# A change to a kernel

A Trainium2 kernel in raw Bass. Each change is traced through the code before it is run; then its result is given, and at the end why.

## The inputs

The reference program's inputs, by name, type and shape:

~~~text
x: float32 [8, 256, 256]
ctx_1024: float32 [8, 256, 256]
mask_Bx1xSxS2_ik1: int32 [8, 1, 256, 256]
mask_BxS2_bf1: bool [8, 256]
L0_xattn_Wq: float32 [256, 256]
L0_xattn_bq: float32 [256]
L0_xattn_Wk: float32 [256, 256]
L0_xattn_bk: float32 [256]
L0_xattn_Wv: float32 [256, 256]
L0_xattn_bv: float32 [256]
L0_xattn_Wo: float32 [256, 256]
L0_xattn_bo: float32 [256]
L0_ffn_router_w: float32 [256, 8]
L0_ffn_router_b: float32 [8]
L0_ffn_we_gate: float32 [8, 256, 256]
L0_ffn_we_up: float32 [8, 256, 256]
L0_ffn_we_down: float32 [8, 256, 256]
L1_xattn_Wq: float32 [256, 256]
L1_xattn_bq: float32 [256]
L1_xattn_Wkv: float32 [256, 512]
L1_xattn_bkv: float32 [512]
L1_xattn_Wp: float32 [256, 256]
L1_xattn_bp: float32 [256]
L1_ffn_Wr: float32 [256, 8]
L1_ffn_W1: float32 [8, 256, 1024]
L1_ffn_W2: float32 [8, 1024, 256]
~~~

## The kernel

This version passes the check below. Parts that the changes do not touch are left out, as marked.

~~~python
from contextlib import ExitStack
import numpy as np
import concourse.bass as bass
from concourse import mybir
ALU = mybir.AluOpType
ACT = mybir.ActivationFunctionType
AX_X = mybir.AxisListType.X
F32 = mybir.dt.float32
F32R = mybir.dt.float32r
BF16 = mybir.dt.bfloat16
I32 = mybir.dt.int32
U32 = mybir.dt.uint32
U8 = mybir.dt.uint8
P = 128
B, S, D = 8, 256, 256
H, HD = 16, 16
C = D // P
RB = 4
QC = S // P
T = B * S // P
RBLOCKS = T // RB
RT_CREDIT = 4
G = 4
HG = H // G
UNITS = G * QC
MAXU = H // 2 * QC
NE = 8
BLK = 512
CAP = int(1.25 * B * S / NE)
FF = 1024
TERM = 3
ROW_MASK = 6 * HD
ROW_MAX = ROW_MASK + 1
ROWS = ROW_MAX + TERM
NEG = -float(np.float32(1e20).view(np.uint32) >> 16 << 16 and np.array([int(np.float32(1e20).view(np.uint32)) & 0xFFFF0000], np.uint32).view(np.float32)[0])
EPS = 1e-5
TWO_ONES = float(np.array([0x3F803F80], np.uint32).view(np.float32)[0])
SCALE = (1.0 / D ** 0.5, 1.0 / HD ** 0.5)
SKIP = 1 << 20
ST_CREDIT, PV_CREDIT, O_CREDIT = 2, 4, 1
class Batch:
    def __init__(self, pair, offset):
        self.pair, self.offset = pair, offset
        self.p = offset % 2
        self.use = pair + offset // 2
        self.n = pair * 2 + offset
        self.tile = None
    def plus(self, k):
        return Batch(self.pair, self.offset + k)
def build(nc, x, ctx_t, mask, mask_t, valid, attn, l0, l1, out):
    stack = ExitStack()
    with stack:
        def sb(name, shape, dt=F32):
            return stack.enter_context(nc.sbuf_tensor(name, shape, dt))
        def sem(name):
            return stack.enter_context(nc.semaphore(name))
        def dram(name, shape, dt):
            return nc.dram_tensor(name, shape, dt, kind="Internal").ap()
        q_parts = dram("q_parts", (2 * B, TERM, D, S), BF16)
        k_parts = dram("k_parts", (2 * B, TERM, D, S), BF16)
        m_parts = dram("m_parts", (2 * B, TERM, H, S), BF16)
        slots_in = dram("slots_in", (NE * CAP, D), F32)
        slots_out = dram("slots_out", (NE * CAP, D), F32)
# ... lines 64 to 78 left out
        ident = sb("ident", [P, P])
        ident16 = sb("ident16", [P, P], BF16)
        below = sb("below", [P, P], BF16)
        ones16 = sb("ones16", [P, P], BF16)
        iota8 = sb("iota8", [P, NE])
        w0_size = 3 * C * D
        with ExitStack() as first:
            def fsb(name, shape, dt=F32):
                return first.enter_context(nc.sbuf_tensor(name, shape, dt))
            w0_part = [[fsb(f"w0_{k}{n}", [P, w0_size], F32R) for n in range(2)] for k in range(2)]
            w0_raw = fsb("w0_raw", [P, w0_size])
            fsb("w0_rest", [P, 2 * 2 * C * FF - 5 * w0_size])
            xnT_part = [fsb(f"xnT_{n}", [P, C, B * S], F32R) for n in range(2)]
            silu = fsb("silu", [P, 2, BLK])
            h0 = fsb("h0", [P, C, BLK])
            h0_high = fsb("h0_high", [P, 2, C, BLK], F32R)
            fsb("h0_rest", [P, 2 * C * BLK])
            h0_part = [h0_high, fsb("h0_low", [P, 2, C, BLK], F32R)]
        ring = sb("ring", [P, 2, 2 * C * FF])
        qk = sb("qk", [P, 2, 2, H, S], BF16)
        prob = sb("prob", [P, 4, HG, S])
        xn_all = sb("xn_all", [P, T, D])
        ctxv = sb("ctxv", [P, C, S])
        mean_var = sb("mean_var", [P, T, 2])
        rstd = sb("rstd", [P, T])
        root = sb("root", [P, 3, T])
        xn = sb("xn", [P, 2, QC, D])
        xnT = sb("xnT", [P, C, S])
        kf = sb("kf", [P, C, S])
        kr = sb("kr", [P, C, S])
        ks = sb("ks", [P, TERM, C, S], BF16)
        qf = sb("qf", [P, C, S])
        qr = sb("qr", [P, C, S])
        qs = sb("qs", [P, TERM, C, S], BF16)
        mask_i = sb("mask_i", [P, 2, QC, S], I32)
        neg_row = mask_i[0:1, :, :, :].rearrange("p a c s -> p (a c s)").bitcast(BF16)
        mask_q = sb("mask_q", [P, 2, QC, S], BF16)
        mask_k = sb("mask_k", [P, 2, QC, S], BF16)
        mx = sb("mx", [P, QC, H])
        m_rest = sb("m_rest", [P, QC, H])
        m_split = sb("m_split", [P, QC, TERM, H], BF16)
        m_T = sb("m_T", [TERM * H, S], BF16)
        v = sb("v", [P, 2, QC, H, 2 * HD])
        oT = sb("oT", [P, S // 32, 32])
        o_inv = sb("o_inv", [P, S // 32])
        o_norm = sb("o_norm", [P, S // 32, 32])
        osb = sb("osb", [P, G // 2, S])
        big = qk[:, :, :, :, :].rearrange("p a b h s -> p (a b h s)").bitcast(F32)
        big_k = big.rearrange("p (a b n) -> p a b n", a=2, b=2)[:, :, 1, :]
        hT = big[:, 0:FF // P * CAP].rearrange("p (f s) -> p f s", f=FF // P)
        eT = big[:, 2560:2560 + 2 * C * CAP].rearrange("p (r c s) -> p r c s", r=2, c=C)
        erow = big[:, 3840:3840 + 2 * 3 * D].rearrange("p (r a d) -> p r a d", r=2, a=3)
        eo = big[:, 5376:5376 + 2 * 3 * D].rearrange("p (r a d) -> p r a d", r=2, a=3)
        pr = prob[:, :, :, :].rearrange("p a h s -> p (a h s)")
        got = pr[:, 0:8 * D].rearrange("p (r d) -> p r d", r=8)
        fin = pr[:, 8 * D:16 * D].rearrange("p (r d) -> p r d", r=8)
        rn = pr[:, 0:2 * RB * D].rearrange("p (r t d) -> p r t d", r=2, t=RB)
        rnT = pr[:, 2 * RB * D:4 * RB * D].rearrange("p (r t c s) -> p r t c s", r=2, t=RB, c=C)
        lg = qr[:, :, :].rearrange("p c s -> p (c s)")[:, 0:T * NE].rearrange("p (t e) -> p t e", t=T)
        small = [a[:, :, :].rearrange("p c s -> p (c s)") for a in (kf, kr)]
        table = T * NE
        lgb = small[0][:, 0:table].rearrange("p (t e) -> p t e", t=T)
        top = small[0][:, table:2 * table].rearrange("p (t e) -> p t e", t=T)
        top_i = small[0][:, 2 * table:3 * table].bitcast(U32).rearrange("p (t e) -> p t e", t=T)
        mv_all = small[1][:, 3 * table:3 * table + 2 * T].rearrange("p (t k) -> p t k", t=T)
        rstd_all = small[1][:, 3 * table + 2 * T:3 * table + 3 * T]
# ... lines 145 to 155 left out
        ps = [stack.enter_context(nc.psum_tensor(f"ps{i}", [P, 512], F32)) for i in range(8)]
        misc, pv_bank = ps[7], ps[6]
        mps = [ps[4], ps[5]]
        o_bank = ps[4]
        names = """ones_again settled const_pool ident_done zeros_set bias_added router_bias_in ctx_in0 ctx_in x_in0 x_in ffn_bias_in valid_in
 qk_ones
# ... lines 162 to 182 left out
        block = stack.enter_context(nc.Block())
        def wait(eng, name, value):
            if not isinstance(value, int) or value > 0:
                eng.wait_ge(s[name] if isinstance(name, str) else name, value)
        def settle(eng):
            eng.sem_inc(s["settled"], 1)
        def qk_value(b, layer):
            return b.use * 96 + 96 if layer == 0 else (b.use - B // 2) * 112 + 96 * (B // 2) + 112
        def load_weights(eng, i, stage):
            done = weights_in[i][stage]
            if stage == 0:
                for w, name in ((wk, "wk"), (wq, "wq"), (wv, "wv")):
                    eng.dma_start(w[i][:, :, :], attn[i][name].rearrange("(c p) n -> p c n", p=P)).then_inc(done, 16)
                for w, name in ((bk, "bk"), (bq, "bq")):
                    eng.dma_start(w[i][:, :], attn[i][name].rearrange("(c p) -> p c", p=P),
                                  allow_slow_non_contiguous=True).then_inc(done, 16)
                eng.dma_start(bv[i][:, :], attn[i]["bv"].rearrange("(o n) -> o n", o=1).broadcast_to([P, D])).then_inc(done, 16)
            else:
                eng.dma_start(wo[i][:, :, :], attn[i]["wo"].rearrange("(g p) n -> p g n", p=P)).then_inc(done, 16)
                eng.dma_start(bo[i][:, :], attn[i]["bo"].rearrange("(o n) -> o n", o=1).broadcast_to([P, D])).then_inc(done, 16)
                eng.dma_start(wr[i][:, :, :], (l0, l1)[i]["wr"].rearrange("(c p) n -> p c n", p=P)).then_inc(done, 16)
        def batches(eng, layer, prologue, iteration):
            prologue(layer)
            base = layer * B // 2
            with eng.Fori(0, (B - 2) // 2) as i:
                for k in range(2):
                    iteration(layer, Batch(i + base, k), i * 2 + k, True, True)
            iteration(layer, Batch(base, B - 2), B - 2, True, False)
            iteration(layer, Batch(base, B - 1), B - 1, False, False)
        @block.sync
        def _(sp):
# ... lines 214 to 220 left out
            def load_mask_q(b, at):
                wait(sp, "mask_q_ready", b.n)
                sp.dma_start(mask_i[:, 0, :, :], mask[at].rearrange("(c p) k -> p c k", p=P)).then_inc(s["mask_in"], 16)
            def load_mask_k(b, at):
                wait(sp, "mask_k_ready", b.n)
                sp.dma_start(mask_i[:, 1, :, :], mask_t[at].rearrange("(c p) q -> p c q", p=P)).then_inc(s["mask_t_in"], 16)
            def write_parts(b):
                sp.wait_ge(s["ks_pool"], b.n * 2 + 2)
                sp.dma_start(k_parts[b.n].rearrange("t (c p) s -> p t c s", p=P), ks[:, :, :, :]).then_inc(s["k_written"], 16)
                sp.wait_ge(s["qs_pool"], b.n * 2 + 2)
                sp.dma_start(q_parts[b.n].rearrange("t (c p) s -> p t c s", p=P), qs[:, :, :, :]).then_inc(s["q_written"], 16)
            def load_half(b, at, layer, half):
                sp.wait_ge(s["k_written"], b.n * 16 + 16)
                sp.wait_ge(s["q_written"], b.n * 16 + 16)
                settle(sp)
                wait(sp, "st_ready", b.n * UNITS - 2 * UNITS + (half + 1) * UNITS // 2)
                heads = slice(half * H // 2, (half + 1) * H // 2)
                for side, parts in ((0, q_parts), (1, k_parts)):
# ... lines 239 to 242 left out
                if layer == 1:
                    row = neg_row[0:1, bass.ds(at * S, S)]
                    sp.dma_start(qk[ROW_MASK:ROW_MASK + 1, b.p, 1, heads, :],
                                 row.rearrange("o (a s) -> o a s", a=1).broadcast_to([1, H // 2, S])).then_inc(qk_loaded[b.p][half], 16)
            def prologue(layer):
                base = layer * B // 2
# ... lines 249 to 263 left out
                for half in range(2):
                    load_half(b1, 1, layer, half)
            def iteration(layer, b, at, more, prep):
                if layer == 0 and prep:
                    load_mask_q(b.plus(2), at + 2)
                if layer == 0 and more:
                    load_mask_k(b.plus(1), at + 1)
                if prep:
                    write_parts(b.plus(2))
                if prep:
                    for half in range(2):
                        load_half(b.plus(2), at + 2, layer, half)
            batches(sp, 0, prologue, iteration)
            if STOP == 1: return
            sp.dma_start(br[:, :], l0["br"].rearrange("(o n) -> o n", o=1).broadcast_to([P, NE])).then_inc(s["router_bias_in"], 16)
            gate_v = l0["gate"].rearrange("e (c p) f -> e p c f", p=P)
            up_v = l0["up"].rearrange("e (c p) f -> e p c f", p=P)
# ... lines 281 to 285 left out
            for stage in range(2):
                load_weights(sp, 1, stage)
            sp.dma_start(key_ok[:, :], valid.rearrange("(o b) s -> o (b s)", o=1).broadcast_to([P, B * S])).then_inc(s["valid_in"], 16)
            sp.dma_start(ok_row[:, :], valid.rearrange("(o b) s -> o (b s)", o=1)).then_inc(s["valid_in"], 16)
            sp.wait_ge(s["zeros_set"], 1)
            sp.dma_start(slots_in.rearrange("(a p) d -> p a d", p=P), xn_all[:, 0:1, :].broadcast_to([P, NE * CAP // P, D])).then_inc(s["slots_zero"], 16)
            batches(sp, 1, prologue, iteration)
            w1_v = l1["w1"].rearrange("e (c p) f -> e p c f", p=P)
# ... lines 294 to 310 left out
        def _(pool):
# ... lines 312 to 321 left out
            pool.wait_ge(s["ident_done"], 3)
            pool.memset(big[ROW_MASK:P, :], TWO_ONES).then_inc(s["qk_ones"], 1)
            pool.wait_ge(s["qk_ones"], 1)
            pool.memset(big_k[ROW_MASK:ROW_MASK + 1, :, :], 0.0).then_inc(s["qk_ones"], 1)
            pool.wait_ge(s["qk_ones"], 2)
            pool.iota(iota8[:, :], pattern=[[1, NE]], base=0, channel_multiplier=0,
                      allow_small_or_imprecise_dtypes=True).then_inc(s["ident_done"], 1)
            def inverse_root(chain, start, root, mean_var, rstd):
                var, y, t = root[:, 0, :], root[:, 1, :], root[:, 2, :]
                settle(pool)
                pool.tensor_scalar(var, mean_var[:, :, 1], EPS, None, ALU.add).then_inc(chain, 1)
                pool.wait_ge(chain, start + 1)
                settle(pool)
                pool.tensor_scalar(y.bitcast(I32), var.bitcast(I32), -0.5, float(0x5F3759DF), ALU.mult, ALU.add).then_inc(chain, 1)
                for k in range(ROOT_NEWTON):
                    pool.wait_ge(chain, start + 2 + 4 * k)
# ... lines 338 to 341 left out
                    settle(pool)
                    pool.tensor_scalar(t, t, -0.5, 1.5, ALU.mult, ALU.add).then_inc(chain, 1)
                    pool.wait_ge(chain, start + 5 + 4 * k)
                    to = rstd[:, :] if k == ROOT_NEWTON - 1 else y
                    pool.tensor_tensor(to, y, t, ALU.mult).then_inc(chain, 1)
            def inv_std(layer, a, z):
                pool.wait_ge(s["ln"], (layer * T + z) * 2)
                inverse_root(s["rstd_ready"], (layer * 2 + (a > 0)) * ROOT_STEPS, root[:, :, a:z], mean_var[:, a:z, :], rstd[:, a:z])
            def k_rest(b):
                pool.wait_ge(s["ks_act"], b.n * 2 + 1)
                pool.tensor_tensor(kr[:, :, :], kf[:, :, :], ks[:, 2, :, :], ALU.subtract).then_inc(s["ks_pool"], 1)
                pool.wait_ge(s["ks_act"], b.n * 2 + 2)
                pool.tensor_tensor(ks[:, 0, :, :], kr[:, :, :], ks[:, 1, :, :], ALU.subtract).then_inc(s["ks_pool"], 1)
            def q_rest(b):
                pool.wait_ge(s["qs_act"], b.n * 2 + 1)
                pool.tensor_tensor(qr[:, :, :], qf[:, :, :], qs[:, 0, :, :], ALU.subtract).then_inc(s["qs_pool"], 1)
                pool.wait_ge(s["qs_act"], b.n * 2 + 2)
                pool.tensor_tensor(qs[:, 2, :, :], qr[:, :, :], qs[:, 1, :, :], ALU.subtract).then_inc(s["qs_pool"], 1)
            def copy_ctx(b, at):
                wait(pool, "v_psum", b.n)
                pool.tensor_copy(ctxv[:, :, :], ctxT[:, :, bass.ds(at * S, S)]).then_inc(s["ctxv_ready"], 1)
            def add_bias(b, at, layer):
                pool.wait_ge(s["xn_ready"], b.n * 2 + 2)
                settle(pool)
                xv = xs[:, bass.ds(at * QC, QC), :]
                pool.tensor_tensor(xv, xv, bo[layer][:, :].rearrange("p (o d) -> p o d", o=1).broadcast_to([P, QC, D]), ALU.add).then_inc(s["bias_added"], 1)
            def mask_for_q(b):
                pool.wait_ge(s["mask_in"], b.n * 16 + 16)
                wait(pool, "mx_done", b.n * MAXU - MAXU)
                settle(pool)
                pool.tensor_scalar(mask_q[:, b.p, :, :], mask_i[:, 0, :, :], 0.0, NEG, ALU.is_equal, ALU.mult).then_inc(s["mask_q_ready"], 1)
            def mask_for_k(b):
                pool.wait_ge(s["mask_t_in"], b.n * 16 + 16)
                wait(pool, "st_ready", b.n * UNITS - UNITS + 1)
                settle(pool)
                pool.tensor_scalar(mask_k[:, b.p, :, :], mask_i[:, 1, :, :], 0.0, NEG, ALU.is_equal, ALU.mult).then_inc(s["mask_k_ready"], 1)
            def prologue(layer):
                base = layer * B // 2
                if layer == 1:
                    pool.wait_ge(s["acc_done"], FFN0_ACC)
                    pool.memset(big[ROW_MASK:P, :], TWO_ONES).then_inc(s["ones_again"], 1)
                    pool.wait_ge(s["ones_again"], 1)
                b0, b1 = Batch(base, 0), Batch(base, 1)
# ... lines 385 to 399 left out
                if layer == 0:
                    pool.wait_ge(s["ctx_in"], 16)
            def iteration(layer, b, at, more, prep):
                if prep:
                    k_rest(b.plus(2))
                if prep:
                    q_rest(b.plus(2))
                add_bias(b, at, layer)
                if more:
                    copy_ctx(b.plus(1), at + 1)
                if layer == 0 and more:
                    mask_for_k(b.plus(1))
                if layer == 0 and prep:
                    mask_for_q(b.plus(2))
            def route_std(layer):
                pool.wait_ge(s["rt_ln"], (layer + 1) * T)
                inverse_root(s["rt_rstd"], layer * ROOT_STEPS, root_all, mv_all, rstd_all)
# ... lines 417 to 421 left out
            def w0_low(e, k, j):
                part = slice(j * C * D, (j + 1) * C * D)
                pool.wait_ge(s["w0_high"], e * 3 + j + 1)
                pool.tensor_tensor(w0_part[k][1][:, part], w0_raw[:, part], w0_part[k][0][:, part], ALU.subtract).then_inc(s["w0_low"], 1)
            def expert0(i, k, more):
                e = i * 2 + k
                for blk in range(T // 4):
                    for f in range(C):
                        pool.wait_ge(s["h_high"], (e * 4 + blk) * C + f + 1)
                        pool.tensor_tensor(h0_part[1][:, blk % 2, f, :], h0[:, f, :], h0_part[0][:, blk % 2, f, :], ALU.subtract).then_inc(s["h_low"], 1)
                    if more and blk > 0:
                        w0_low(e + 1, 1 - k, blk - 1)
# ... lines 434 to 446 left out
            for t in range(T):
                pool.indirect_dma_start(slots_in[:, :], bass.IndirectOffsetOnAxis(ap=slot[:, 0, t:t + 1], axis=0),
                                        xn_all[:, t, :], None, bounds_check=NE * CAP - 1, oob_is_err=False).then_inc(s["scattered"], 16)
            for k in range(2):
                pool.wait_ge(eo_stored[k], 32 * (NE // 2) + HID_CREDIT)
# ... lines 452 to 457 left out
        def _(act):
# ... lines 459 to 466 left out
            def write_max(b):
                act.wait_ge(s["mT_ready"], b.n + 1)
                settle(act)
                act.dma_start(m_parts[b.n].rearrange("t h s -> (t h) s"), m_T[:, :]).then_inc(s["m_written"], 16)
            def load_max(b):
                act.wait_ge(s["m_written"], b.n * 16 + 16)
                settle(act)
                wait(act, "st_ready", b.n * UNITS - UNITS + 1)
                settle(act)
                act.dma_start(qk[ROW_MAX:ROWS, b.p, 0, :, :],
                             m_parts[b.n]).then_inc(m_loaded[b.p], 16)
            def k_high(b):
                act.wait_ge(s["kf_ready"], b.n * 2 + 2)
                wait(act, "k_written", b.n * 16)
                act.activation(ks[:, 2, :, :], kf[:, :, :], ACT.Copy).then_inc(s["ks_act"], 1)
            def k_mid(b):
                act.wait_ge(s["ks_pool"], b.n * 2 + 1)
                act.activation(ks[:, 1, :, :], kr[:, :, :], ACT.Copy).then_inc(s["ks_act"], 1)
            def q_evac(b, layer):
                act.wait_ge(s["q_psum"], b.n + 1)
                wait(act, "qs_pool", b.n * 2)
                for c in range(C):
                    act.activation(qf[:, c, :], misc[:, c * S:(c + 1) * S], ACT.Identity, bias=bq[layer][:, c:c + 1]).then_inc(s["qf_ready"], 1)
            def q_high(b):
                act.wait_ge(s["qf_ready"], b.n * 2 + 2)
                wait(act, "q_written", b.n * 16)
                act.activation(qs[:, 0, :, :], qf[:, :, :], ACT.Copy).then_inc(s["qs_act"], 1)
            def q_mid(b):
                act.wait_ge(s["qs_pool"], b.n * 2 + 1)
                act.activation(qs[:, 1, :, :], qr[:, :, :], ACT.Copy).then_inc(s["qs_act"], 1)
            def xnT_evac(b):
                act.wait_ge(s["xnT_psum"], b.n + 1)
                wait(act, "q_psum", b.n)
                act.activation(xnT[:, :, :], misc[:, :].rearrange("p (c s) -> p c s", c=C), ACT.Copy).then_inc(s["xnT_ready"], 1)
            def exp(b, u, layer):
                unit = b.n * UNITS + u
                act.wait_ge(s["st_ready"], unit + 1)
                act.wait_ge(s["pv_done"], unit - 3 + PV_CREDIT)
                for half in range(2):
                    ins = act.activation(prob[:, u % 4, 2 * half:2 * half + 2, :],
                                         ps[2 * (u % 2) + half][:, :].rearrange("p (h s) -> p h s", h=2), ACT.Exp, scale=SCALE[layer])
                ins.then_inc(s["exp_done"], 1)
            def prologue(layer):
# ... lines 510 to 520 left out
                load_max(Batch(layer * B // 2, 0))
            def iteration(layer, b, at, more, prep):
                b2 = b.plus(2)
                exp(b, 0, layer)
# ... lines 525 to 576 left out
            def rows_evac(k, e):
                act.wait_ge(s["eT_psum"], e + 1)
                for c in range(C):
                    ins = act.activation(eT[:, k, c, :], ps[c][:, 0:CAP], ACT.Copy)
                ins.then_inc(s["eT_done"], 1)
            def expert(i, k, more):
                e = i * 2 + k
                for f in range(0, FF // P, 2):
# ... lines 585 to 598 left out
            with act.Fori(0, NE // 2 - 1) as i:
                for k in range(2):
                    expert(i, k, True)
            expert(NE // 2 - 1, 0, True)
            expert(NE // 2 - 1, 1, False)
        @block.tensor
        def _(pe):
            def k_proj(b, at, layer):
                wait(pe, "v_ready", b.n - 1)
                for m in range(C):
                    for c in range(C):
                        ins = pe.matmul(misc[:, m * S:(m + 1) * S], wk[layer][:, c, m * P:(m + 1) * P],
                                        ctxT[:, c, bass.ds(at * S, S)], start=(c == 0), stop=(c == C - 1), skip_group_check=True)
                ins.then_inc(s["k_psum"], 1)
            def xn_transpose(b):
                pe.wait_ge(s["xn_ready"], b.n * 2 + 2)
                pe.wait_ge(s["kf_ready"], b.n * 2 + 2)
                for c in range(C):
                    for t in range(QC):
                        ins = pe.transpose(misc[:, c * S + t * P:c * S + (t + 1) * P], xn[:, b.p, t, c * P:(c + 1) * P], ident[:, :])
                ins.then_inc(s["xnT_psum"], 1)
            def q_proj(b, layer):
                pe.wait_ge(s["xnT_ready"], b.n + 1)
                for m in range(C):
                    for c in range(C):
                        ins = pe.matmul(misc[:, m * S:(m + 1) * S], wq[layer][:, c, m * P:(m + 1) * P],
                                        xnT[:, c, :], start=(c == 0), stop=(c == C - 1), skip_group_check=True)
                ins.then_inc(s["q_psum"], 1)
            def v_proj(b, layer):
                pe.wait_ge(s["ctxv_ready"], b.n + 1)
                pe.wait_ge(s["mT_ready"], b.n + 1)
                for t in range(QC):
                    for c in range(C):
                        ins = pe.matmul(misc[:, t * D:(t + 1) * D], ctxv[:, c, t * P:(t + 1) * P], wv[layer][:, c, :],
                                        start=(c == 0), stop=(c == C - 1), skip_group_check=True)
                ins.then_inc(s["v_psum"], 1)
            def max_unit(b, g, k, layer):
                if k == 0 and g % 2 == 0:
                    pe.wait_ge(qk_loaded[b.p][g // 2], qk_value(b, layer))
                if k == 0 and g == 0:
                    if layer == 0:
                        pe.wait_ge(s["mask_q_ready"], b.n + 1)
                    wait(pe, "resid", b.n - 1 + O_CREDIT)
                pair, c = k // 2, k % 2
                wait(pe, "mx_done", b.n * MAXU + 4 * g + k - 1)
                bank = mps[k % 2]
                for j in range(2):
                    h = g * HG + 2 * pair + j
                    ins = pe.matmul(bank[:, j * S:(j + 1) * S], qk[0:ROW_MASK + 1, b.p, 0, h, c * P:(c + 1) * P],
                                    qk[0:ROW_MASK + 1, b.p, 1, h, :], start=(j == 0), stop=(layer == 1), skip_group_check=True)
                if layer == 0:
                    ins = pe.matmul(bank[:, :].rearrange("p (h s) -> p h s", h=2), ident16[:, :],
                                    mask_q[:, b.p, c:c + 1, :].broadcast_to([P, 2, S]), start=False, stop=True, skip_group_check=True)
                ins.then_inc(s["max_psum"], 1)
            def max_transpose(b):
                pe.wait_ge(s["m_chain"], b.n * 4 + 4)
                wait(pe, "qf_ready", b.n * 2 + 2)
                settle(pe)
                for c in range(QC):
                    ins = pe.transpose(misc[0:TERM * H, :].bitcast(BF16)[:, c * P:(c + 1) * P],
                                       m_split[:, c, :, :].rearrange("p t h -> p (t h)"), ident16[:, :])
                ins.then_inc(s["mT_psum"], 1)
            def scores(b, u, half, layer):
                g, c = u // QC, u % QC
                if half == 0:
                    if u == 0:
                        pe.wait_ge(m_loaded[b.p], b.use * 16 + 16)
                        if layer == 0:
                            pe.wait_ge(s["mask_k_ready"], b.n + 1)
                    pe.wait_ge(s["exp_done"], b.n * UNITS + u - 1 + ST_CREDIT)
                bank = ps[2 * (u % 2) + half]
                for j in range(2):
                    h = g * HG + 2 * half + j
                    ins = pe.matmul(bank[:, j * S:(j + 1) * S], qk[0:ROWS, b.p, 1, h, c * P:(c + 1) * P],
                                    qk[0:ROWS, b.p, 0, h, :], start=(j == 0), stop=(layer == 1), skip_group_check=True)
                if layer == 0:
                    ins = pe.matmul(bank[:, :].rearrange("p (h s) -> p h s", h=2), ident16[:, :],
                                    mask_k[:, b.p, c:c + 1, :].broadcast_to([P, 2, S]), start=False, stop=True, skip_group_check=True)
                if half == 1:
                    ins.then_inc(s["st_ready"], 1)
            def values(b, u):
                g, c = u // QC, u % QC
                if u == 0:
                    pe.wait_ge(s["v_ready"], b.n + 1)
                pe.wait_ge(s["exp_done"], b.n * UNITS + u + 1 + ST_CREDIT)
                if c == 0:
                    pe.wait_ge(s["o_read"], b.n * G + g + O_CREDIT)
                for j in range(HG):
                    ins = pe.matmul(pv_bank[32 * j:32 * j + 32, 0:S], v[:, b.p, c, g * HG + j, :],
                                    prob[:, u % 4, j, :], start=(c == 0), stop=(c == QC - 1), tile_position=(0, 32 * j), skip_group_check=True)
                ins.then_inc(s["pv_done"], 1)
            def o_proj(b, layer):
                pe.wait_ge(s["o_ready"], b.n * G // 2 + G // 2 + O_CREDIT)
                for t in range(QC):
                    for g in range(G // 2):
                        ins = pe.matmul(o_bank[:, t * D:(t + 1) * D], osb[:, g, t * P:(t + 1) * P], wo[layer][:, g, :],
                                        start=(g == 0), stop=(g == G // 2 - 1), skip_group_check=True)
                ins.then_inc(s["oproj"], 1)
# ... lines 697 to 721 left out
            def k_again(b, at, layer):
                for m in range(C):
                    for c in range(C):
                        ins = pe.matmul(misc[:, m * S:(m + 1) * S], wk[layer][:, c, m * P:(m + 1) * P],
                                        ctxT[:, c, at * S:(at + 1) * S], start=(c == 0), stop=(c == C - 1), skip_group_check=True)
                ins.then_inc(s["k_psum"], 1)
            def iteration(layer, b, at, more, prep):
                b1, b2 = b.plus(1), b.plus(2)
                for u in range(UNITS):
                    first = more and u < G
                    scores(b, u, 0, layer)
                    if first:
                        max_unit(b1, u, 0, layer)
                    scores(b, u, 1, layer)
                    if first:
                        max_unit(b1, u, 1, layer)
                    if u > 0:
                        values(b, u - 1)
                    if first:
                        max_unit(b1, u, 2, layer)
                    if prep and u == 0:
                        k_proj(b2, at + 2, layer)
                    if prep and u == 1:
                        xn_transpose(b2)
                    if prep and u == 2:
                        q_proj(b2, layer)
                    if first:
                        max_unit(b1, u, 3, layer)
                    if more and u == 5:
                        if prep:
                            pe.wait_ge(s["qf_ready"], b2.n * 2 + 2)
                        else:
                            pe.wait_ge(s["v_ready"], b.n + 1)
                        max_transpose(b1)
                values(b, UNITS - 1)
                if more:
                    v_proj(b1, layer)
                    pe.wait_ge(s["mx_done"], (b.n + 2) * MAXU)
                else:
                    pe.wait_ge(s["resid"], b.n + O_CREDIT)
                o_proj(b, layer)
            def route(layer):
                pe.wait_ge(s["resid"], (layer + 1) * B + O_CREDIT)
                with pe.Fori(0, RBLOCKS // 2) as i:
                    for k in range(2):
                        n = i * 2 + k + layer * RBLOCKS
                        pe.wait_ge(s["rt_Tcopy"], n * 2 - 2 + RT_CREDIT)
                        for t in range(RB):
                            pe.wait_ge(s["rt_xn"], n * RB + t + 1)
                            for c in range(C):
                                ins = pe.transpose(ps[2 * k + t // 2][:, (t % 2 * C + c) * P:(t % 2 * C + c + 1) * P],
                                                   rn[:, k, t, c * P:(c + 1) * P], ident[:, :])
                            if t % 2 == 1:
                                ins.then_inc(s["rt_T"], 1)
                    for k in range(2):
                        n = i * 2 + k + layer * RBLOCKS
                        pe.wait_ge(s["rt_Tcopy"], n * 2 + 2 + RT_CREDIT)
                        pe.wait_ge(s["rt_lgcopy"], n - 1 + RT_CREDIT)
                        for t in range(RB):
                            for c in range(C):
                                ins = pe.matmul(ps[4 + k][:, t * NE:(t + 1) * NE], rnT[:, k, t, c, :], wr[layer][:, c, :],
                                                start=(c == 0), stop=(c == C - 1), skip_group_check=True)
                        ins.then_inc(s["rt_lg"], 1)
            for name in ("rt_T", "rt_lg"):
# ... lines 786 to 793 left out
            HALVES = ((0, 0), (0, 1), (1, 0))
            def gate_up(k, blk, f):
                for j in range(2):
                    for c in range(C):
                        base = (j * C + c) * D + f * P
                        for a, z in HALVES:
                            ins = pe.matmul(ps[2 * f + j][:, :], w0_part[k][a][:, base:base + P], xnT_part[z][:, c, blk * BLK:(blk + 1) * BLK],
                                            start=(c == 0 and (a, z) == HALVES[0]), stop=(c == C - 1 and (a, z) == HALVES[-1]), skip_group_check=True)
                ins.then_inc(s["gu_psum"], 1)
            def down(n, k, r):
                pe.wait_ge(s["h_low"], n * C + C + GU_CREDIT)
                for t in range(4):
                    pe.wait_ge(s["acc_done"], n * 4 + t - 3 + ACC_CREDIT)
                    for f in range(C):
                        base = (2 * C + f) * D
                        for a, z in HALVES:
                            ins = pe.matmul(ps[4 + t][:, 0:D], h0_part[z][:, r, f, t * P:(t + 1) * P], w0_part[k][a][:, base:base + D],
                                            start=(f == 0 and (a, z) == HALVES[0]), stop=(f == C - 1 and (a, z) == HALVES[-1]), skip_group_check=True)
                    ins.then_inc(s["down_psum"], 1)
# ... lines 813 to 827 left out
            pe.matmul(ps[4][:, 0:T * NE], below[:, :], hot_v, start=True, stop=True)
            pe.matmul(ps[5][:, 0:T * NE], ones16[:, :], hot_v, start=True, stop=True).then_inc(s["route_pe"], 1)
            pe.wait_ge(s["route_vec"], ROUTE1_SLOTS)
            pe.wait_ge(s["rt_lgcopy"], 2 * RBLOCKS + RT_CREDIT)
            def rows_transpose(i, k, e):
                pe.wait_ge(er_in[k], i * 32 + 32)
                pe.wait_ge(s["eT_done"], e + HID_CREDIT)
                for c in range(C):
                    for a in range(3):
                        n = P if a < 2 else CAP - 2 * P
                        ins = pe.transpose(ps[c][:, a * P:a * P + n], erow[0:n, k, a, c * P:(c + 1) * P], ident[0:n, 0:n])
                ins.then_inc(s["eT_psum"], 1)
            def expert(i, k, more):
                e = i * 2 + k
                pe.wait_ge(w1_in[k], i * 32 + 32)
# ... lines 843 to 865 left out
            with pe.Fori(0, NE // 2 - 1) as i:
                for k in range(2):
                    expert(i, k, True)
            expert(NE // 2 - 1, 0, True)
            expert(NE // 2 - 1, 1, False)
        @block.vector
        def _(dve):
            dve.memset(xn_all[:, 0, :], 0.0).then_inc(s["zeros_set"], 1)
            dve.memset(v[:, :, :, :, HD:2 * HD], 1.0).then_inc(s["ones_set"], 1)
            dve.memset(all_ok[:, :], 1).then_inc(s["ones_set"], 1)
            def norm_stats(layer, a, z):
                for t in range(a, z):
                    dve.bn_stats(stats_all[:, t, :], xs[:, t, :]).then_inc(s["ln"], 1)
                dve.wait_ge(s["ln"], (layer * T + a) * 2 + z - a)
                for t in range(a, z):
                    dve.bn_aggr(mean_var[:, t, :], stats_all[:, t, :]).then_inc(s["ln"], 1)
            def norm_apply(b, at):
                wait(dve, "xnT_psum", b.n - 1)
                settle(dve)
                for t in range(QC):
                    dve.tensor_scalar(xn[:, b.p, t, :], xs[:, bass.ds(at * QC + t, 1), :].rearrange("p a d -> p (a d)"),
                                      mean_var[:, bass.ds(at * QC + t, 1), 0:1].rearrange("p a o -> p (a o)"), rstd[:, bass.ds(at * QC + t, 1)],
                                      ALU.subtract, ALU.mult).then_inc(s["xn_ready"], 1)
            def k_evac(b, at, layer):
                dve.wait_ge(s["k_psum"], b.n + 1)
                wait(dve, "ks_pool", b.n * 2)
                ok = all_ok[:, :] if layer == 0 else key_ok[:, bass.ds(at * S, S)]
                for c in range(C):
                    dve.scalar_tensor_tensor(out=kf[:, c, :], in0=misc[:, c * S:(c + 1) * S], scalar=bk[layer][:, c:c + 1], in1=ok,
                                             op0=ALU.add, op1=ALU.mult).then_inc(s["kf_ready"], 1)
            def v_evac(b, layer):
                dve.wait_ge(s["v_psum"], b.n + 1)
                dve.tensor_tensor(v[:, b.p, :, :, 0:HD], misc[:, :].rearrange("p (t h d) -> p t h d", t=QC, h=H),
                                  bv[layer][:, :].rearrange("p (o h d) -> p o h d", o=1, h=H).broadcast_to([P, QC, H, HD]), ALU.add).then_inc(s["v_ready"], 1)
            def reduce_max(b, g):
                for k in range(4):
                    pair, c = 2 * g + k // 2, k % 2
                    dve.wait_ge(s["max_psum"], b.n * MAXU + 4 * g + k + 1)
                    dve.tensor_reduce(mx[:, c, 2 * pair:2 * pair + 2], mps[k % 2][:, :].rearrange("p (h s) -> p h s", h=2),
                                      AX_X, ALU.max).then_inc(s["mx_done"], 1)
            def split_max(b):
                dve.wait_ge(s["mx_done"], b.n * MAXU + MAXU)
                wait(dve, "mT_psum", b.n)
                dve.tensor_scalar(m_split[:, :, 0, :], mx[:, :, :], -1.0, None, ALU.mult).then_inc(s["m_chain"], 1)
                dve.wait_ge(s["m_chain"], b.n * 4 + 1)
                dve.scalar_tensor_tensor(out=m_rest[:, :, :], in0=mx[:, :, :], scalar=-1.0, in1=m_split[:, :, 0, :],
                                         op0=ALU.mult, op1=ALU.subtract).then_inc(s["m_chain"], 1)
                dve.wait_ge(s["m_chain"], b.n * 4 + 2)
                dve.tensor_copy(m_split[:, :, 1, :], m_rest[:, :, :]).then_inc(s["m_chain"], 1)
                dve.wait_ge(s["m_chain"], b.n * 4 + 3)
                dve.tensor_tensor(m_split[:, :, 2, :], m_rest[:, :, :], m_split[:, :, 1, :], ALU.subtract).then_inc(s["m_chain"], 1)
            def max_evac(b):
                dve.wait_ge(s["mT_psum"], b.n + 1)
                wait(dve, "m_written", b.n * 16)
                dve.tensor_copy(m_T[:, :], misc[0:TERM * H, :].bitcast(BF16)[:, 0:S]).then_inc(s["mT_ready"], 1)
            def normalise(b, g):
                n = b.n * G + g
                dve.wait_ge(s["pv_done"], b.n * UNITS + 2 * g + 2 + PV_CREDIT)
                dve.wait_ge(s["o_chain"], n * 2 + O_CREDIT)
                dve.transpose(oT[:, :, :].rearrange("p a r -> p (a r)"), pv_bank[:, 0:S]).then_inc(s["o_read"], 1)
                dve.wait_ge(s["o_read"], n + 1 + O_CREDIT)
                dve.reciprocal(o_inv[:, :], oT[:, :, HD]).then_inc(s["o_chain"], 1)
                dve.wait_ge(s["o_chain"], n * 2 + 1 + O_CREDIT)
                if g % 2 == 0:
                    dve.wait_ge(s["o_ready"], b.n * G // 2 + g // 2 + O_CREDIT)
                rows = slice(g % 2 * HD, (g % 2 + 1) * HD)
                dve.tensor_tensor(o_norm[:, :, rows], oT[:, :, 0:HD], o_inv[:, :].rearrange("p (a o) -> p a o", o=1).broadcast_to([P, S // 32, HD]), ALU.mult).then_inc(s["o_chain"], 1)
                if g % 2 == 1:
                    dve.wait_ge(s["o_chain"], n * 2 + 2 + O_CREDIT)
                    if g == 1:
                        dve.wait_ge(s["oproj"], b.n + O_CREDIT)
                    dve.transpose(osb[:, g // 2, :], o_norm[:, :, :].rearrange("p a r -> p (a r)")).then_inc(s["o_ready"], 1)
            def residual(b, at):
                dve.wait_ge(s["oproj"], b.n + 1 + O_CREDIT)
                dve.wait_ge(s["bias_added"], b.n + 1)
                xv = xs[:, bass.ds(at * QC, QC), :]
                dve.tensor_tensor(xv, o_bank[:, :].rearrange("p (t d) -> p t d", t=QC), xv, ALU.add).then_inc(s["resid"], 1)
                dve.wait_ge(s["resid"], b.n + 1 + O_CREDIT)
                settle(dve)
                for t in range(QC):
                    dve.bn_stats(stats_all[:, bass.ds(at * QC + t, 1), :].rearrange("p a k -> p (a k)"),
                                 xs[:, bass.ds(at * QC + t, 1), :].rearrange("p a d -> p (a d)")).then_inc(s["rt_stats"], 1)
            def prologue(layer):
                base = layer * B // 2
                if layer == 0:
                    dve.wait_ge(s["x_in0"], 32)
                    dve.wait_ge(s["ones_set"], 2)
                else:
                    dve.wait_ge(s["acc_done"], FFN0_ACC)
                    dve.wait_ge(s["valid_in"], 32)
                dve.wait_ge(weights_in[layer][0], 16 * 6)
                b0, b1 = Batch(base, 0), Batch(base, 1)
                norm_stats(layer, 0, 2 * QC)
                k_evac(b0, 0, layer)
                dve.wait_ge(s["rstd_ready"], (layer * 2 + 1) * ROOT_STEPS)
                norm_apply(b0, 0)
                k_evac(b1, 1, layer)
                norm_apply(b1, 1)
                if layer == 0:
                    dve.wait_ge(s["x_in"], 16)
                norm_stats(layer, 2 * QC, T)
                b = Batch(base, 0)
                for g in range(G):
                    reduce_max(b, g)
                split_max(b)
                max_evac(b)
                v_evac(b, layer)
                dve.wait_ge(s["rstd_ready"], (layer * 2 + 2) * ROOT_STEPS)
            def iteration(layer, b, at, more, prep):
                b1, b2 = b.plus(1), b.plus(2)
                if prep:
                    norm_apply(b2, at + 2)
                if more:
                    reduce_max(b1, 0)
                if prep:
                    k_evac(b2, at + 2, layer)
                if more:
                    reduce_max(b1, 1)
                if more:
                    reduce_max(b1, 2)
                normalise(b, 0)
                if more:
                    reduce_max(b1, 3)
                normalise(b, 1)
                if more:
                    split_max(b1)
                    max_evac(b1)
                normalise(b, 2)
                normalise(b, 3)
                if more:
                    v_evac(b1, layer)
                residual(b, at)
            def route(layer):
                dve.wait_ge(s["rt_stats"], (layer + 1) * T)
                for t in range(T):
                    dve.bn_aggr(mv_all[:, t, :], stats_all[:, t, :]).then_inc(s["rt_ln"], 1)
                dve.wait_ge(s["rt_rstd"], (layer + 1) * ROOT_STEPS)
                with dve.Fori(0, RBLOCKS // 2) as i:
                    for k in range(2):
                        n = i * 2 + k + layer * RBLOCKS
                        dve.wait_ge(s["rt_T"], n * 2 - 2 + RT_CREDIT)
                        dve.wait_ge(s["rt_copy"], n - 1 + RT_CREDIT)
                        settle(dve)
                        for t in range(RB):
                            tile = (i * 2 + k) * RB + t
                            dve.tensor_scalar(rn[:, k, t, :], xs[:, bass.ds(tile, 1), :].rearrange("p a d -> p (a d)"),
                                              mv_all[:, bass.ds(tile, 1), 0:1].rearrange("p a o -> p (a o)"), rstd_all[:, bass.ds(tile, 1)],
                                              ALU.subtract, ALU.mult).then_inc(s["rt_xn"], 1)
                    for k in range(2):
                        n = i * 2 + k + layer * RBLOCKS
                        if layer == 0:
# ... lines 1017 to 1019 left out
                            dve.wait_ge(s["rt_high"], n + 1)
                            settle(dve)
                            dve.tensor_tensor(lo, rnT[:, k, :, :, :], hi, ALU.subtract).then_inc(s["rt_copy"], 1)
                        else:
# ... lines 1024 to 1028 left out
            def link(ins):
                ins.then_inc(s["route_vec"], 1)
                route_count[0] += 1
                dve.wait_ge(s["route_vec"], route_count[0])
            def bc(a):
                return a.rearrange("p (t o) -> p t o", o=1).broadcast_to([P, T, NE])
            def per_e(a):
                return a.rearrange("p (o e) -> p o e", o=1).broadcast_to([P, T, NE])
# ... lines 1037 to 1067 left out
            def add_down(n, e, blk):
                for t in range(4):
                    tile = blk * 4 + t
                    dve.wait_ge(s["down_psum"], n * 4 + t + 1)
                    dve.wait_ge(s["acc_done"], n * 4 + t - T + ACC_CREDIT + 1)
                    dve.scalar_tensor_tensor(out=xs[:, tile, :], in0=ps[4 + t][:, 0:D],
                                             scalar=gate[:, 0, tile, bass.ds(e, 1)], in1=xs[:, tile, :], op0=ALU.mult, op1=ALU.add).then_inc(s["acc_done"], 1)
            dve.sem_inc(s["acc_done"], ACC_CREDIT)
            dve.sem_inc(s["h_done"], GU_CREDIT)
            def w0_high(e, k, j):
                part = slice(j * C * D, (j + 1) * C * D)
                if j == 0:
                    dve.wait_ge(s["w0_in"], (e + 1) * 48)
                dve.tensor_copy(w0_part[k][0][:, part], w0_raw[:, part]).then_inc(s["w0_high"], 1)
            def expert0(i, k, more):
                e = i * 2 + k
                for blk in range(T // 4):
# ... lines 1085 to 1141 left out
            for t in range(T):
                dve.scalar_tensor_tensor(out=xs[:, t, :], in0=xn_all[:, t, :], scalar=wts[:, 3, t:t + 1], in1=xs[:, t, :],
                                         op0=ALU.mult, op1=ALU.add).then_inc(s["x_plus"], 1)
            with dve.Fori(0, NE // 2) as i:
                for k in range(2):
                    e = i * 2 + k
                    for f in range(1, FF // P, 2):
                        dve.wait_ge(s["hid_psum"], e * (FF // P) + f + 1)
                        dve.tensor_scalar(hT[:, f, :], ps[3][:, 0:CAP], 0.0, None, ALU.max).then_inc(s["hid_vec"], 1)
            dve.wait_ge(s["x_plus"], T)
            for t in range(T):
# ... lines 1153 to 1155 left out
                dve.scalar_tensor_tensor(out=fin[:, t % 8, :], in0=got[:, t % 8, :], scalar=wts[:, 2, t:t + 1], in1=xs[:, t, :],
                                         op0=ALU.mult, op1=ALU.add).then_inc(s["fin_done"], 1)
STOP = 0
ROOT_NEWTON = 3
ROOT_STEPS = 2 + 4 * ROOT_NEWTON
GU_CREDIT, ACC_CREDIT, EO_CREDIT, HID_CREDIT = 2, T + 1, 4, 1
# ... lines 1162 to 1167 left out
def _by_channel(w):
    return w.reshape(w.shape[:-1] + (H, HD)).swapaxes(-1, -2).reshape(w.shape)
def _by_pairs(w):
    return w.reshape(G // 2, 2, HG, HD, D).swapaxes(1, 2).reshape(D, D)
def kernel(**inputs):
# ... lines 1173 to 1192 left out
    for name, arr in lay.items():
        arr = np.ascontiguousarray(arr)
        arrays[f"in_{name}"] = arr
        ap[name] = nc.dram_tensor(f"in_{name}", arr.shape, mybir.dt.from_np(arr.dtype), kind="ExternalInput").ap()
    out = nc.dram_tensor("out_0", (B, S, D), F32, kind="ExternalOutput").ap()
# ... lines 1198 to 1204 left out
~~~

## The check

Each version is built for the chip and then run in the instruction-level simulator with its race detector on. The run must end, and the outputs must be finite and agree with the reference within bounds. A version can fail by a data race, a semaphore race, a deadlock, NaN or inf, wrong values, a read of memory that it has not written, or a refusal by the build. The simulator fills memory that was never written with NaN and refuses most reads of bytes that still belong to an earlier tile.

## Change 1, to the kernel above

~~~diff
--- before.py
+++ after.py
@@ -33,6 +33,7 @@
 ROW_MAX = ROW_MASK + 1
 ROWS = ROW_MAX + TERM
 NEG = -float(np.float32(1e20).view(np.uint32) >> 16 << 16 and np.array([int(np.float32(1e20).view(np.uint32)) & 0xFFFF0000], np.uint32).view(np.float32)[0])
+LOWEST = float(np.finfo(np.float32).min)
 EPS = 1e-5
 TWO_ONES = float(np.array([0x3F803F80], np.uint32).view(np.float32)[0])
 SCALE = (1.0 / D ** 0.5, 1.0 / HD ** 0.5)
@@ -114,6 +115,7 @@
         neg_row = mask_i[0:1, :, :, :].rearrange("p a c s -> p (a c s)").bitcast(BF16)
         mask_q = sb("mask_q", [P, 2, QC, S], BF16)
         mask_k = sb("mask_k", [P, 2, QC, S], BF16)
+        masked = sb("masked", [P, 2, 2, S], BF16)
         mx = sb("mx", [P, QC, H])
         m_rest = sb("m_rest", [P, QC, H])
         m_split = sb("m_split", [P, QC, TERM, H], BF16)
@@ -636,8 +638,6 @@
                 if k == 0 and g % 2 == 0:
                     pe.wait_ge(qk_loaded[b.p][g // 2], qk_value(b, layer))
                 if k == 0 and g == 0:
-                    if layer == 0:
-                        pe.wait_ge(s["mask_q_ready"], b.n + 1)
                     wait(pe, "resid", b.n - 1 + O_CREDIT)
                 pair, c = k // 2, k % 2
                 wait(pe, "mx_done", b.n * MAXU + 4 * g + k - 1)
@@ -645,10 +645,7 @@
                 for j in range(2):
                     h = g * HG + 2 * pair + j
                     ins = pe.matmul(bank[:, j * S:(j + 1) * S], qk[0:ROW_MASK + 1, b.p, 0, h, c * P:(c + 1) * P],
-                                    qk[0:ROW_MASK + 1, b.p, 1, h, :], start=(j == 0), stop=(layer == 1), skip_group_check=True)
-                if layer == 0:
-                    ins = pe.matmul(bank[:, :].rearrange("p (h s) -> p h s", h=2), ident16[:, :],
-                                    mask_q[:, b.p, c:c + 1, :].broadcast_to([P, 2, S]), start=False, stop=True, skip_group_check=True)
+                                    qk[0:ROW_MASK + 1, b.p, 1, h, :], start=(j == 0), stop=(j == 1), skip_group_check=True)
                 ins.then_inc(s["max_psum"], 1)
             def max_transpose(b):
                 pe.wait_ge(s["m_chain"], b.n * 4 + 4)
@@ -747,7 +744,7 @@
                         q_proj(b2, layer)
                     if first:
                         max_unit(b1, u, 3, layer)
-                    if more and u == 5:
+                    if more and u == 6:
                         if prep:
                             pe.wait_ge(s["qf_ready"], b2.n * 2 + 2)
                         else:
@@ -897,12 +894,22 @@
                 dve.wait_ge(s["v_psum"], b.n + 1)
                 dve.tensor_tensor(v[:, b.p, :, :, 0:HD], misc[:, :].rearrange("p (t h d) -> p t h d", t=QC, h=H),
                                   bv[layer][:, :].rearrange("p (o h d) -> p o h d", o=1, h=H).broadcast_to([P, QC, H, HD]), ALU.add).then_inc(s["v_ready"], 1)
-            def reduce_max(b, g):
+            def reduce_max(b, g, layer):
                 for k in range(4):
                     pair, c = 2 * g + k // 2, k % 2
                     dve.wait_ge(s["max_psum"], b.n * MAXU + 4 * g + k + 1)
-                    dve.tensor_reduce(mx[:, c, 2 * pair:2 * pair + 2], mps[k % 2][:, :].rearrange("p (h s) -> p h s", h=2),
-                                      AX_X, ALU.max).then_inc(s["mx_done"], 1)
+                    if layer == 1:
+                        dve.tensor_reduce(mx[:, c, 2 * pair:2 * pair + 2], mps[k % 2][:, :].rearrange("p (h s) -> p h s", h=2),
+                                          AX_X, ALU.max).then_inc(s["mx_done"], 1)
+                        continue
+                    if g == 0 and k == 0:
+                        dve.wait_ge(s["mask_q_ready"], b.n + 1)
+                    wait(dve, "mx_done", b.n * MAXU + 4 * g + k - 1)
+                    settle(dve)
+                    for j in range(2):
+                        ins = dve.tensor_tensor_reduce(masked[:, k % 2, j, :], mps[k % 2][:, j * S:(j + 1) * S], mask_q[:, b.p, c, :], 1.0, LOWEST,
+                                                       ALU.add, ALU.max, mx[:, c, 2 * pair + j:2 * pair + j + 1])
+                    ins.then_inc(s["mx_done"], 1)
             def split_max(b):
                 dve.wait_ge(s["mx_done"], b.n * MAXU + MAXU)
                 wait(dve, "mT_psum", b.n)
@@ -966,7 +973,7 @@
                 norm_stats(layer, 2 * QC, T)
                 b = Batch(base, 0)
                 for g in range(G):
-                    reduce_max(b, g)
+                    reduce_max(b, g, layer)
                 split_max(b)
                 max_evac(b)
                 v_evac(b, layer)
@@ -976,16 +983,16 @@
                 if prep:
                     norm_apply(b2, at + 2)
                 if more:
-                    reduce_max(b1, 0)
+                    reduce_max(b1, 0, layer)
                 if prep:
                     k_evac(b2, at + 2, layer)
                 if more:
-                    reduce_max(b1, 1)
+                    reduce_max(b1, 1, layer)
                 if more:
-                    reduce_max(b1, 2)
+                    reduce_max(b1, 2, layer)
                 normalise(b, 0)
                 if more:
-                    reduce_max(b1, 3)
+                    reduce_max(b1, 3, layer)
                 normalise(b, 1)
                 if more:
                     split_max(b1)
~~~

### Trace

1. Hunks in order.
 - `LOWEST`: a new constant, the lowest finite fp32.
 - `masked`: new SBUF `[P, 2, 2, S]` bf16, 2*2*256*2 = 2048 bytes per partition.
 - `max_unit`: drops PE's wait on `mask_q_ready`.
 - `max_unit`: drops the layer 0 identity matmul of `mask_q` into `mps`; `stop` becomes `(j == 1)`.
 - PE `iteration`: `max_transpose(b1)` moves from u == 5 to u == 6.
 - `reduce_max`: in layer 0 uses two `tensor_tensor_reduce` per unit, reading `mps` and `mask_q`, writing `masked` and `mx`, with waits on `mask_q_ready` and `mx_done`.
 - Call sites pass `layer`.

2. Space. Does `masked` move an alias? The `first` stack is overlaid by `ring`, `qk`, `prob` and `xn_all`, all allocated before `masked`. For example, `w0_*` fills 32768 bytes, the size of `ring`. `masked` follows `mask_k`, so those overlays stay. Some allocations are left out, so no total can be formed; growth is 2 KiB.

3. PSUM bits in `max_unit`. At k = 0, `bank` is ps[4]; j = 0 has `start=True`, clears the whole bank's bits and writes columns 0..255. j = 1 writes columns 256..511 without start, finds the bits clear, and overwrites. The Trainium skill's PSUM page says exactly this, and that `last_mm` has no observable effect. The j = 0 columns therefore hold a finished product even though only j = 1 carries stop, and `skip_group_check=True` stands. The increment is on the j = 1 matmul; the skill says matmuls complete in program order, so both columns are ready at `max_psum`.

4. What else did the removed PE wait order? Pool wrote row 96 of `qk` by `memset(big[ROW_MASK:P, :], TWO_ONES)` and the zeroing of `big_k`. PE reads `qk[0:ROW_MASK + 1, ...]`, and `mask_q_ready` from Pool would have carried that order. Does another chain carry it? Pool waits `qk_ones` at 1 before the second memset and at 2 after it, then runs `k_rest`, which increments `ks_pool`. SP waits `ks_pool` in `write_parts`, `load_half` waits `k_written` and `q_written`, and PE waits `qk_loaded`. The chain Pool, SP, DMA, PE holds. In layer 1 the old wait was absent anyway, and `ones_again` is waited by Pool before its prologue continues.

5. Who writes `mask_q` before DVE reads it? Pool's `mask_for_q(b)` increments `mask_q_ready`. DVE waits `mask_q_ready >= b.n + 1` at g = 0, k = 0. For b.n = 0 that is 1, for b.n = 1 it is 2; later g and k are later in DVE order. `b.p` is a Python integer, so the slice has shape [P, 256].

6. Overwriting `mask_q`. For batch n, Pool waits `mx_done >= n * 16 - 16`, which is every unit of batches 0..n-2. n = 2 needs 16: all four g by four k of batch 0. The increments now come from the second reduce of each unit. The first reduce precedes it on a queue that the skill calls strict FIFO for VectorE; the increment on j = 1 thus covers j = 0's reads too. The slot of batch 0 is free when batch 2 is written.

7. `masked` slots. Unit n = b.n*16 + 4g + k writes slot k % 2 and waits `mx_done >= n - 1`, so units 0..n-2 have completed. First trips: n = 0 waits nothing, n = 1 waits 0, n = 2 waits 1, so unit 0 has finished before its slot is written again. At batch 1, g = 0, k = 0: 16 - 1 = 15, so unit 14, slot 0, is done. The last, n = 127, waits 126. j selects disjoint halves. Nothing reads `masked`, so it cannot pass stale bytes. The wait sits on DVE for DVE's own earlier increments, already queued, so it cannot block.

8. `mx`. Each reduce writes one column `2 * pair + j`; c in 0..1, pair 0..7, j 0..1 covers all 32 entries. `split_max` waits for `b.n * 16 + 16`. Before the next batch writes `mx`, `split_max` has waited `m_chain` past its second read. Ordered.

9. PSUM bank sharing. PE rewrites a bank for unit n after `mx_done >= n - 1`, which is unit n-2, the previous user of that bank; its increment comes after both DVE reads of that bank. `o_bank` is ps[4]: PE still waits `resid`, and `o_proj` waits `mx_done >= (b.n + 2) * MAXU`. No collision opens.

10. Operand legality. One tensor input is in PSUM (fp32) and one in SBUF (bf16). The skill allows at most one PSUM tensor input, and only SBUF pairs bear on the start quadrant rule. The accumulator lands in fp32 `mx`; the bf16 output goes to SBUF. The op is a maximum, not a low-precision sum. The Trainium skill does not describe this instruction's argument order; 1.0 and LOWEST read naturally as scale and starting value.

11. Values. NEG has a bf16-exact pattern. In fp32 a score plus NEG rounds to NEG, as it did when PE accumulated it. Unmasked entries add zero. The maximum equals the former one, and a fully masked row gives NEG, finite and above LOWEST. `scores` still adds `mask_k`. The exponent shift is unchanged.

12. Does u == 6 close a cycle? DVE runs `normalise(b, 1)`, `split_max`, `max_evac`, then `normalise(b, 2)`. `normalise(b, 1)` needs `values(b, 3)`, issued at u = 4. `values(b, 4)` at u = 5 needs `o_read >= 4*b.n + 3`, met by `normalise(b, 0)` and `(b, 1)` plus the credit, both before `max_evac`. `values(b, 5)` at u = 6 has c = 1 and no `o_read` wait. Then `max_transpose` releases `max_evac`. `values(b, 6)` at u = 7 needs `normalise(b, 2)`, after `max_evac`. Position 6 is the last that works, and it works on these lines.

13. ACT's part. `values(b, 5)` before the transpose needs `exp(b, 5)`. If `write_max(b1)` stood before that exp, a cycle would close; ACT's `iteration` is partly left out, so this place stays undecided. `scores(b, 6)` needs only exp 4.

14. Does the moved mask wait block DVE anew? Formerly DVE's first `max_psum` wait already sat behind PE's `mask_q_ready`. Pool's `mask_for_q(b1)` comes in an earlier iteration and needs nothing later from DVE. `misc` between u = 5 and u = 6 has no other user: `q_proj` is at u = 2 and `v_proj` follows u = 7.

15. Weighing. No printed line yields a fault. The riskiest new access is DVE's read of `mask_q` against Pool's rewrite, closed by `wait(pool, "mx_done", b.n * MAXU - MAXU)`. What remains open is ACT's unseen order against u == 6 and the new instruction's build rules. The forecast is that the version passes.

Verdict before the run: it passes the check (chance of passing: 77 in 100).

### Result

The version passed the check.

## Why change 1 passed

A near version failed with a data race:

~~~text
RaceCondition: Single-core race (core 0)
WRITE(masked) without proper synchronization with prior op WRITE(masked) which is DVE instruction #44, but this WRITE is only synchronized with DVE instructions through #31.
Prior Instruction I-5461 : DVE TENSOR_TENSOR_REDUCE_ADD_MAX out=[dt.bfloat16@masked_set:[[512, 128], [1, 256]], dt.float32@mx_set:[[32, 128], [1, 1]]] in=[dt.float32@ps4_set:[[512, 128], [1, 256]], dt.bfloat16@mask_q_set:[[1024, 128], [1, 256]], -340282346638528860000000000000000000000, 1] isa_opcode=174 verify=True op_name=TENSOR_TENSOR_REDUCE_ADD_MAX rd1_en=True subdim=0 shape=CustomDveShape.TTSS imm2=0.0 row=1 perf_max=0 stateful=False 
[cut]
~~~

From that version to this one:

~~~diff
--- before.py
+++ after.py
@@ -116,5 +116,5 @@
         mask_q = sb("mask_q", [P, 2, QC, S], BF16)
         mask_k = sb("mask_k", [P, 2, QC, S], BF16)
-        masked = sb("masked", [P, 2, S], BF16)
+        masked = sb("masked", [P, 2, 2, S], BF16)
         mx = sb("mx", [P, QC, H])
         m_rest = sb("m_rest", [P, QC, H])
@@ -905,7 +905,8 @@
                     if g == 0 and k == 0:
                         dve.wait_ge(s["mask_q_ready"], b.n + 1)
+                    wait(dve, "mx_done", b.n * MAXU + 4 * g + k - 1)
                     settle(dve)
                     for j in range(2):
-                        ins = dve.tensor_tensor_reduce(masked[:, j, :], mps[k % 2][:, j * S:(j + 1) * S], mask_q[:, b.p, c, :], 1.0, LOWEST,
+                        ins = dve.tensor_tensor_reduce(masked[:, k % 2, j, :], mps[k % 2][:, j * S:(j + 1) * S], mask_q[:, b.p, c, :], 1.0, LOWEST,
                                                        ALU.add, ALU.max, mx[:, c, 2 * pair + j:2 * pair + j + 1])
                     ins.then_inc(s["mx_done"], 1)
~~~

The easiest break was the scratch `masked`. Each `tensor_tensor_reduce` must write it although nothing reads it, so later units on DVE rewrite the same bytes.

In the near version the output was `masked[:, j, :]`, the same two halves for every unit, with no `mx_done` wait in `reduce_max`. The message blames a WRITE of `masked` against DVE instruction #44, another WRITE of `masked`, synchronised only through #31. The prior one, I-5461, reads ps4, hence an even `k`. The later one is not printed; likely it is the next unit, odd `k`, same half. The rule comes from the message: DVE queue order alone does not order two DVE writes for the checker.

The passing version indexes `masked[:, k % 2, j, :]` and adds `wait(dve, "mx_done", b.n * MAXU + 4 * g + k - 1)`. Unit n rewrites the slot of unit n-2, and `mx_done >= n - 1` means units 0..n-2 are done.

PE's own `mx_done` wait before `max_psum` has the same value, so it may already carry that order. The wait alone would leave the write of unit n-1 to the same half uncovered, since its value reaches only unit n-2; whether the second slot alone suffices is not run. Since `masked` is never read, harm on a chip is doubtful, and the pass does not settle it.

The trace in hindsight. Step 7 decided it: the two slots, the `mx_done` value n - 1, and the trips 1, 2, 16 and 127 all recount correctly. Step 15 names the `mask_q` rewrite as riskiest, while the near version broke at `masked`, which step 7 had closed. Step 12's claim that u == 6 is the last workable place recounts: `values(b, 6)` at u = 7 needs `o_read` at 4*b.n + 4. Step 13 rested on ACT's left-out `iteration`, and step 10 on the reading of 1.0 and LOWEST. The pass settles both for this check: no deadlock, no refusal, values within bounds.

To carry over. When a fused reduce on DVE must write a scratch nobody reads, check that each rewrite of its bytes is ordered by a semaphore wait covering the earlier write, counting slots against the value waited for; queue order alone did not satisfy this race detector.
